# A change to a kernel

A Trainium2 kernel in raw Bass. Each change is traced through the code before it is run; then its result is given, and at the end why.

## The inputs

From the reference program:

~~~python
kernel_name = 'mk_flamingo_gated_d2_seqx_r8_f527b0'
~~~

The reference program's inputs, by name, type and shape:

~~~text
x: float32 [8, 256, 128]
ctx_1024: float32 [8, 256, 128]
itok_BxS_0_255: int32 [8, 256]
g_xattn: float32 [2]
g_ffn: float32 [2]
L0_xattn_igate_kernel: float32 [384, 8]
L0_xattn_igate_bias: float32 [8]
L0_xattn_fgate_kernel: float32 [384, 8]
L0_xattn_fgate_bias: float32 [8]
L0_ffn_q_w: float32 [1024, 128]
L0_ffn_k_w: float32 [1024, 128]
L0_ffn_v_w: float32 [64, 128, 128]
L0_ffn_o_w: float32 [64, 128, 128]
L0_ffn_sel_v_w: float32 [64, 128]
L0_ffn_sel_o_w: float32 [64, 128]
L0_ffn_route_scale: float32 [1]
L1_xattn_Wqkv: float32 [4, 384, 128]
L1_xattn_bqkv: float32 [4, 384]
L1_xattn_Wo: float32 [4, 128, 128]
L1_xattn_bo: float32 [4, 128]
L1_xattn_Wq_c: float32 [4, 128, 128]
L1_xattn_Wkv_c: float32 [4, 256, 128]
L1_xattn_Wo_c: float32 [4, 128, 128]
L1_xattn_Wg: float32 [4, 512, 128]
L1_xattn_Wu: float32 [4, 512, 128]
L1_xattn_Wd: float32 [4, 128, 512]
L1_xattn_n1: float32 [4, 128]
L1_xattn_n2: float32 [4, 128]
L1_xattn_n3: float32 [4, 128]
L1_xattn_nf: float32 [128]
L1_ffn_ln_g: float32 [128]
L1_ffn_ln_b: float32 [128]
L1_ffn_Wr: float32 [128, 7]
L1_ffn_W1: float32 [7, 128, 512]
L1_ffn_W3: float32 [7, 128, 512]
L1_ffn_W2: float32 [7, 512, 128]
L1_ffn_W1s: float32 [128, 512]
L1_ffn_W3s: float32 [128, 512]
L1_ffn_W2s: float32 [512, 128]
~~~

## The kernel

This version passes the check below. Parts that the changes do not touch are left out, as marked.

~~~python
import concourse.bass as bass
from concourse import mybir
from contextlib import ExitStack
FP32 = mybir.dt.float32
BF16 = mybir.dt.bfloat16
R32 = mybir.dt.float32r
HIGH, LOW = 0, 1
HALVES = ((HIGH, HIGH), (HIGH, LOW), (LOW, HIGH), (LOW, LOW))
ALU = mybir.AluOpType
ACT = mybir.ActivationFunctionType
AX = mybir.AxisListType
P = 128
B, S, D = 8, 256, 128
TB = S // P
NT = B * TB
NTOK = B * S
# ... lines 17 to 19 left out
class Memory:
    def __init__(self, nc, stack):
        self.nc, self.stack = nc, stack
    def sb(self, name, shape, dtype=FP32):
        return self.stack.enter_context(self.nc.sbuf_tensor(name, shape, dtype))
    def bank(self, name, dtype=FP32, cols=512):
        return self.stack.enter_context(self.nc.psum_tensor(name, [P, cols], dtype))
    def sem(self, name):
        return self.stack.enter_context(self.nc.semaphore(name))
def load_inputs(nc, k, io):
    with ExitStack() as stack:
# ... lines 31 to 34 left out
        x_in, ctx_in, g_in = m.sem("x_in"), m.sem("ctx_in"), m.sem("g_in")
        const_made, transposed = m.sem("const_made"), m.sem("ctx_transposed")
# ... lines 37 to 69 left out
        def _(act):
            act.wait_ge(g_in, 32)
            nc.scalar.activation(k.gate[:], graw[:], ACT.Tanh)
            for c in range(4):
                act.wait_ge(transposed, 4 * c + 4)
                nc.scalar.activation(k.ctxT[:, 512 * c:512 * c + 512], banks[c][:], ACT.Copy)
# ... lines 76 to 123 left out
def mlstm(nc, k, io):
    NH, HD = 8, 16
    with ExitStack() as stack:
        m = Memory(nc, stack)
        XnT = m.sb("m_XnT", [P, NTOK])
        with ExitStack() as inner:
            layer_norm(nc, k, k.X, Memory(nc, inner).sb("m_Xn", [P, NT, D]), XnT, tag="m_")
        aT, enT = m.sb("aT", [P, NT, NH]), m.sb("enT", [P, NT, NH])
        neg_max2, sel2 = m.sb("neg_max2", [NH, 2, NTOK], R32), m.sb("sel2", [NH, NH, P], R32)
        with ExitStack() as inner:
            n = Memory(nc, inner)
            neg_max, sel = n.sb("neg_max", [NH, NTOK]), n.sb("sel", [NH, NH, P])
            mlstm_gates(nc, k, io, XnT, neg_max, aT, enT, sel)
            split_halves(nc, [(neg_max, neg_max2)], [(sel, sel2)], "m")
        HO = m.sb("HO", [P, NT, NH, HD + 1])
        mlstm_heads(nc, k, io, XnT, neg_max2, aT, sel2, HO)
        mlstm_finish(nc, k, enT, HO)
def mlstm_gates(nc, k, io, XnT, neg_max, aT, enT, sel):
    NH = 8
    with ExitStack() as stack:
# ... lines 144 to 146 left out
        IG, F, T, CS, A, M = (m.sb("g_" + n, [NH, NTOK]) for n in ("IG", "F", "T", "CS", "A", "M"))
        banks = [m.bank(f"gate_bank{i}") for i in range(8)]
        w_in, projected, pre_ready, abs_ready, log_ready = (m.sem("mg_" + n) for n in ("w_in", "projected", "pre_ready", "abs_ready", "log_ready"))
        a_ready, sum_ready, en_ready, transposed = (m.sem("mg_" + n) for n in ("a_ready", "sum_ready", "en_ready", "transposed"))
        block = stack.enter_context(nc.Block())
        @block.sync
        def _(sp):
            sp.dma_start(wi[:], io["L0_xattn_igate_kernel"].rearrange("(c p) n -> p c n", p=P)).then_inc(w_in, 16)
            sp.dma_start(wf[:], io["L0_xattn_fgate_kernel"].rearrange("(c p) n -> p c n", p=P)).then_inc(w_in, 16)
            sp.dma_start(bi[:], io["L0_xattn_igate_bias"].rearrange("(n a) -> n a", a=1)).then_inc(w_in, 16)
            sp.dma_start(bf[:], io["L0_xattn_fgate_bias"].rearrange("(n a) -> n a", a=1)).then_inc(w_in, 16)
        @block.gpsimd
        def _(pool):
            nc.gpsimd.memset(sel[:], 0.0)
            pool.drain()
            nc.gpsimd.affine_select(out=sel[:], in_=sel[:], compare_op=ALU.not_equal, fill=1.0,
                                    base=0, pattern=[[-1, NH], [0, P]], channel_multiplier=1)
        @block.tensor
        def _(pe):
            pe.wait_ge(w_in, 64)
            for c in range(4):
                for g, w in enumerate((wi, wf)):
                    for part, src in enumerate((XnT, k.ctxT, k.ctxT)):
                        last = nc.tensor.matmul(banks[4 * g + c][0:NH, :], w[:, part, :], src[:, 512 * c:512 * c + 512],
                                                start=part == 0, stop=part == 2)
                    last.then_inc(projected, 1)
            pe.wait_ge(a_ready, 1)
            pe.wait_ge(en_ready, 1)
            for t in range(NT):
                nc.tensor.transpose(banks[0][:, NH * t:NH * t + NH], A[:, P * t:P * t + P], k.ident[0:NH, 0:NH])
                last = nc.tensor.transpose(banks[1][:, NH * t:NH * t + NH], M[:, P * t:P * t + P], k.ident[0:NH, 0:NH])
            last.then_inc(transposed, 1)
        @block.scalar
        def _(act):
            for c in range(4):
                act.wait_ge(projected, 2 * c + 2)
                nc.scalar.activation(IG[:, 512 * c:512 * c + 512], banks[c][0:NH, :], ACT.Identity, bias=bi[:, 0:1])
                nc.scalar.activation(F[:, 512 * c:512 * c + 512], banks[4 + c][0:NH, :], ACT.Identity, bias=bf[:, 0:1]).then_inc(pre_ready, 1)
            act.wait_ge(abs_ready, 1)
            nc.scalar.activation(T[:], T[:], ACT.Exp, scale=-1.0)
            act.drain()
            nc.scalar.activation(T[:], T[:], ACT.Ln, bias=k.ones[0:NH, 0:1]).then_inc(log_ready, 1)
            act.wait_ge(sum_ready, 1)
            nc.scalar.activation(M[:], CS[:], ACT.Exp, scale=-1.0).then_inc(en_ready, 1)
        @block.vector
        def _(dve):
            dve.wait_ge(pre_ready, 4)
            nc.vector.scalar_tensor_tensor(T[:], F[:], -1.0, F[:], ALU.mult, ALU.max).then_inc(abs_ready, 1)
            dve.wait_ge(log_ready, 1)
            nc.vector.scalar_tensor_tensor(F[:], F[:], 0.0, T[:], ALU.min, ALU.subtract)
            dve.drain()
            for b in range(B):
                row = slice(S * b, S * b + S)
                nc.vector.tensor_tensor_scan(CS[:, row], k.ones[0:NH, 0:S], F[:, row], 0.0, ALU.mult, ALU.add)
            dve.drain()
            nc.vector.tensor_tensor(A[:], IG[:], CS[:], ALU.subtract).then_inc(a_ready, 1)
            dve.drain()
            for b in range(B):
                row = slice(S * b, S * b + S)
                nc.vector.tensor_tensor_scan(M[:, row], A[:, row], A[:, row], -3e38, ALU.max, ALU.max)
            dve.drain()
            nc.vector.tensor_scalar(neg_max[:], M[:], -1.0, None, ALU.mult)
            nc.vector.tensor_tensor(CS[:], CS[:], M[:], ALU.add).then_inc(sum_ready, 1)
            dve.wait_ge(transposed, 1)
            nc.vector.tensor_copy(aT[:].rearrange("p t h -> p (t h)"), banks[0][:, 0:NT * NH])
            nc.vector.tensor_copy(enT[:].rearrange("p t h -> p (t h)"), banks[1][:, 0:NT * NH])
def split_halves(nc, pairs, exact, tag):
    with ExitStack() as stack:
        high_ready = Memory(nc, stack).sem(tag + "_high_ready")
        block = stack.enter_context(nc.Block())
        @block.scalar
        def _(act):
            for src, dst in pairs:
                nc.scalar.activation(dst[:, HIGH, :], src[:], ACT.Copy).then_inc(high_ready, 1)
            for src, dst in exact:
                nc.scalar.activation(dst[:], src[:], ACT.Copy)
        @block.vector
        def _(dve):
            for i, (src, dst) in enumerate(pairs):
                dve.wait_ge(high_ready, i + 1)
                nc.vector.tensor_tensor(dst[:, LOW, :], src[:], dst[:, HIGH, :].bitcast(FP32), ALU.subtract)
def mlstm_heads(nc, k, io, XnT, neg_max2, aT, sel2, HO):
    NH, HD = 8, 16
# ... lines 230 to 245 stand in the diff
            sp.dma_start(k.v_w[:], io["L0_ffn_v_w"].rearrange("e d p -> d e p")).then_inc(k.experts_in, 16)
# ... lines 247 to 265 stand in the diff
                        for i, (kh, qh) in enumerate(HALVES):
                            last = nc.tensor.matmul(sc[h % 2][:, at:at + n], k16[:, h, kh, keys:keys + P], q16[:, h, qh, first:first + n],
                                                    start=i == 0, stop=i == len(HALVES) - 1)
                    last.then_inc(scored, 1)
                    for first, at, n in ((0, 0, S), (P, S, P)):
                        for half in (HIGH, LOW):
                            nc.tensor.matmul(ex[h % 2][:, at:at + n], sel2[:, h, :], neg_max2[:, half, bass.ds(b * S + first, n)], start=half == HIGH, stop=False)
                        last = nc.tensor.matmul(ex[h % 2][:, at:at + P], k.identb[:], k.causalb[:, 1, :], start=False, stop=True)
                    last.then_inc(exponents, 1)
                scores(0)
                for h in range(NH):
                    if h + 1 < NH:
                        scores(h + 1)
                    pe.wait_ge(weighted, b * NH + (h + 1))
                    c = CT[:, h % 2, :]
                    v = lambda jt: k.ctx_ones[:, bass.ds(b * TB + jt, 1), h, :].rearrange("p a d -> p (a d)")
                    o = lambda t: ob[:, (t * NH + h) * (HD + 1):(t * NH + h + 1) * (HD + 1)]
                    nc.tensor.matmul(o(0), c[:, 0:P], v(0), start=True, stop=True)
                    nc.tensor.matmul(o(1), c[:, P:S], v(0), start=True, stop=False)
                    nc.tensor.matmul(o(1), c[:, S:W], v(1), start=False, stop=True).then_inc(summed, 1)
                pe.wait_ge(stored, b + 1)
        @block.scalar
        def _(act):
            with act.Fori(0, B) as b:
                nc.scalar.activation(a_now[:], aT[:, bass.ds(b * TB, TB), :], ACT.Copy)
                act.drain()
                for h in range(NH):
                    act.wait_ge(exponents, b * NH + (h + 1))
                    if h >= 2:
                        act.wait_ge(weighted, b * NH + (h - 1))
                    nc.scalar.activation(DT[:, h % 2, 0:S], ex[h % 2][:, 0:S], ACT.Exp, bias=a_now[:, 0, h:h + 1])
                    nc.scalar.activation(DT[:, h % 2, S:W], ex[h % 2][:, S:W], ACT.Exp, bias=a_now[:, 1, h:h + 1]).then_inc(decayed, 1)
                act.wait_ge(summed, b * NH + NH)
                nc.scalar.activation(HO[:, bass.ds(b * TB, TB), :, :].rearrange("p t h d -> p (t h d)"), ob[:, 0:TB * NH * (HD + 1)], ACT.Copy).then_inc(stored, 1)
        @block.vector
        def _(dve):
            with dve.Fori(0, B) as b:
                for h in range(NH):
                    dve.wait_ge(decayed, b * NH + (h + 1))
                    if h >= 2:
                        dve.wait_ge(summed, b * NH + (h - 1))
                    nc.vector.scalar_tensor_tensor(CT[:, h % 2, :], sc[h % 2][:, 0:W], HD ** -0.5, DT[:, h % 2, :],
                                                   ALU.mult, ALU.mult).then_inc(weighted, 1)
def mlstm_finish(nc, k, enT, HO):
    NH, HD = 8, 16
    G = NT * NH
    with ExitStack() as stack:
        m = Memory(nc, stack)
        den, ms, rms = m.sb("den", [P, G]), m.sb("ms", [P, G]), m.sb("rms", [P, G])
        Hn, SQ = m.sb("Hn", [P, G, HD]), m.sb("SQ", [P, G, HD])
        ms_ready, rms_ready = m.sem("ms_ready"), m.sem("rms_ready")
        block = stack.enter_context(nc.Block())
        ho = HO[:].rearrange("p t h d -> p (t h) d")
        @block.vector
        def _(dve):
            nc.vector.scalar_tensor_tensor(den[:], ho[:, :, HD], -1.0, ho[:, :, HD], ALU.mult, ALU.max)
            dve.drain()
            nc.vector.tensor_tensor(den[:], den[:], enT[:].rearrange("p t h -> p (t h)"), ALU.max)
            dve.drain()
            nc.vector.tensor_scalar(den[:], den[:], 1e-6, None, ALU.add)
            dve.drain()
            nc.vector.reciprocal(den[:], den[:])
            dve.drain()
            nc.vector.tensor_tensor(Hn[:], ho[:, :, 0:HD], den[:].unsqueeze(2).broadcast_to([P, G, HD]), ALU.mult)
            dve.drain()
            nc.vector.tensor_tensor(SQ[:], Hn[:], Hn[:], ALU.mult)
            dve.drain()
            nc.vector.tensor_reduce(ms[:], SQ[:], AX.X, ALU.add)
            dve.drain()
            nc.vector.tensor_scalar(ms[:], ms[:], 1.0 / HD, 1e-6, ALU.mult, ALU.add).then_inc(ms_ready, 1)
            dve.wait_ge(rms_ready, 1)
            nc.vector.tensor_tensor(Hn[:], Hn[:], rms[:].unsqueeze(2).broadcast_to([P, G, HD]), ALU.mult)
            dve.drain()
            x = k.X[:].rearrange("p t d -> p (t d)")
            nc.vector.scalar_tensor_tensor(x, Hn[:].rearrange("p g d -> p (g d)"), k.gate[:, 0:1], x, ALU.mult, ALU.add)
        @block.gpsimd
        def _(pool):
            pool.wait_ge(ms_ready, 1)
            nc.gpsimd.tensor_tensor(rms[:], ms[:], k.minus_half[:, 0:G], ALU.pow).then_inc(rms_ready, 1)
def top_two(nc, dve, p, one1, one2, m1, m2, scratch, first, rev, groups, n):
# ... lines 346 to 362 left out
def switch_head(nc, k, io):
    NH, E = 8, 8
    with ExitStack() as stack:
        m = Memory(nc, stack)
        Xn, XnT = m.sb("s_Xn", [P, NT, D]), m.sb("s_XnT", [P, NTOK])
        layer_norm(nc, k, k.X, Xn, XnT, tag="s_")
        G = m.sb("router_gates", [P, NT, 2, NH, E])
        QK = m.sb("QK", [P, NH, P])
        with ExitStack() as inner:
            switch_gates(nc, k, io, Memory(nc, inner), XnT, G, QK)
        switch_attention(nc, k, io, XnT, G, QK, Xn)
# ... lines 374 to 378 left out
def switch_gates(nc, k, io, m, XnT, G, QK):
    NH, E = 8, 8
# ... lines 381 to 389 left out
    w_in, sel_t, sel_c, qk_made, logits, exped = (m.sem("sg_" + n) for n in ("w_in", "sel_t", "sel_c", "qk_made", "logits", "exped"))
# ... lines 391 to 399 left out
    def _(pe):
# ... lines 401 to 403 left out
        for t in range(NT):
            nc.tensor.matmul(banks[t // 4][:, t % 4 * P:t % 4 * P + P], XnT[:, P * t:P * t + P], selT[:],
# ... lines 406 to 441 left out
def switch_attention(nc, k, io, XnT, G, QK, out):
    NH, E = 8, 8
    STEPS = 4 * NH
    with ExitStack() as stack:
# ... lines 446 to 452 left out
        sem = lambda n: m.sem("sa_" + n)
        xb_ready, z_made, z_copied, scored, maxed = (sem(n) for n in ("xb_ready", "z_made", "z_copied", "scored", "maxed"))
        exped, turned, turn_copied, ctx_made, ctx_copied = (sem(n) for n in ("exped", "turned", "turn_copied", "ctx_made", "ctx_copied"))
        pair_made, product_made, halved, product_free, values_ready = (sem(n) for n in ("pair_made", "product_made", "halved", "product_free", "values_ready"))
        block = stack.enter_context(nc.Block())
        @block.tensor
        def _(pe):
            pe.wait_ge(k.experts_in, k.EXPERTS_IN)
            with pe.Fori(0, B) as b:
# ... lines 462 to 464 left out
                def scores(h):
# ... lines 466 to 468 left out
                    last.then_inc(scored, 1)
# ... lines 470 to 503 left out
        def _(act):
            with act.Fori(0, B) as b:
                nc.scalar.activation(xb[:], XnT[:, bass.ds(b * S, S)], ACT.Copy).then_inc(xb_ready, 1)
# ... lines 507 to 527 left out
        def _(dve):
            dve.sem_inc(product_made, 2)
            with dve.Fori(0, B) as b:
                def find_max(h):
                    dve.wait_ge(scored, b * NH + (h + 1))
# ... lines 533 to 542 left out
                def gated_values(h):
                    for t in range(TB):
                        gated(4 * h - 2 + t if h else t, G[:, bass.ds(b * TB + t, 1), 0, h, :].rearrange("p a e -> p (a e)"))
                find_max(0)
                gated_values(0)
                for h in range(NH):
# ... lines 549 to 553 left out
                    for t in range(TB):
                        nc.vector.tensor_scalar(wo[:, t, :], G[:, bass.ds(b * TB + t, 1), 1, h, :].rearrange("p a e -> p (a e)"),
# ... lines 556 to 562 left out
        def _(pool):
            pool.sem_inc(product_free, 2)
            with pool.Fori(0, B) as b:
                for n in range(STEPS):
# ... lines 567 to 576 left out
                    y = out[:, bass.ds(b * TB + t, 1), :].rearrange("p a d -> p (a d)")
# ... lines 578 to 595 left out
class DecoderConstants:
    def __init__(self, m):
        self.cos, self.sin = m.sb("cos", [P, S]), m.sb("sin", [P, S])
        self.rot = m.sb("rot", [P, P])
        self.spread = m.sb("spread", [P, 2, 2, 4, P], R32)
# ... lines 601 to 604 left out
def decoder_constants(nc, k, io, c):
    SCALE = 8 ** -0.5
    with ExitStack() as stack:
# ... lines 608 to 612 left out
        loaded, iota_made = m.sem("dc_loaded"), m.sem("dc_iota_made")
# ... lines 614 to 654 left out
def decoder_layers(nc, k, io, c, XX):
    NH, HD, PAIRS = 16, 8, B // 2
    HG, ROWS = 4, 32
    ONE = 2 * HD
    SCALE = HD ** -0.5
# ... lines 660 to 668 left out
    with ExitStack() as stack:
# ... lines 670 to 676 left out
        qs, ks = rows("qs", [P, 4, S], R32), [rows("ks", [P, 4, S], R32), rows("ks_memory", [P, 4, S], R32)]
        V = rows("V", [P, TB, NH * P], R32)
        OT, o, oT = rows("OT", [P, 4, S]), rows("o", [P, TB, D]), rows("oT", [P, S])
        qk, turned_sin = m.sb("d_qk", [P, 2, S]), m.sb("d_turned_sin", [P, 2, S])
        kc, vc = m.sb("d_kc", [P, 2, S]), m.sb("d_vc", [P, 2, TB * D])
        qc, vf = m.sb("d_qc", [P, S]), m.sb("d_vf", [P, TB * D])
        halves = m.sb("d_halves", [P, 2, 2, S], R32)
# ... lines 684 to 686 left out
        prob, probT = m.sb("d_prob", [P, 2, 512]), m.sb("d_probT", [P, 4, 2, 512], R32)
# ... lines 688 to 691 left out
        sem = lambda n: m.sem("dl_" + n)
        both = lambda n: [sem(n + str(r)) for r in range(2)]
        w_in, w_read, w_turned, w_ready, zeros_set = (sem(n) for n in ("w_in", "w_read", "w_turned", "w_ready", "zeros_set"))
        ss_ready, r_ready, h_ready, h_turned, hT_ready = (both(n) for n in ("ss_ready", "r_ready", "h_ready", "h_turned", "hT_ready"))
        qk_made, qk_biased, qk_turned, roped = (both(n) for n in ("qk_made", "qk_biased", "qk_turned", "roped"))
        mem_ready, memory_made, memory_in, memory_halved = (sem(n) for n in ("mem_ready", "memory_made", "memory_in", "memory_halved"))
# ... lines 698 to 700 left out
        scored, maxed, exped, turned, high_ready, low_ready, attended, O_copied = (
            sem(n) for n in ("scored", "maxed", "exped", "turned", "high_ready", "low_ready", "attended", "O_copied"))
# ... lines 703 to 718 left out
        def _(sp):
            with sp.Fori(0, LAYERS) as l:
                sp.wait_ge(w_read, l + 1)
                def load(at, n, name, cols):
                    w = io["L1_xattn_" + name][bass.ds(l, 1)]
# ... lines 724 to 737 left out
        def _(pe):
# ... lines 739 to 741 left out
            with pe.Fori(0, LAYERS) as l:
# ... lines 743 to 772 left out
                def turn_qk(it, r, banks):
                    pe.wait_ge(qk_biased[r], it + 1)
                    nc.tensor.matmul(banks[1][:], c.rot[:], qk[:].rearrange("p c s -> p (c s)"), start=True, stop=True).then_inc(qk_turned[r], 1)
# ... lines 776 to 789 left out
                def pair(bp, last_pair):
# ... lines 791 to 879 left out
                    def scores(turn, n):
# ... lines 881 to 884 left out
                        for t, keys_n, col in TILES[kind]:
# ... lines 886 to 890 left out
                            else:
                                last = nc.tensor.matmul(A[n % 2][:, col:col + keys_n], k.identb[:],
                                                        c.blocked[:, bass.ds(bp * (2 * TB) + (r * TB + t), 1), :].rearrange("p a s -> p (a s)"),
                                                        start=False, stop=True)
                        last.then_inc(scored, 1)
                    def weighted(turn, n):
# ... lines 897 to 910 left out
                    for turn in range(4):
                        kind = TURNS[turn][1]
                        for n in range(NH):
# ... lines 914 to 922 left out
                            if at >= 2:
                                weighted((at - 2) // NH, (at - 2) % NH)
                            steps_after(turn, n)
                    def last_weighted():
                        for n in (NH - 2, NH - 1):
                            pe.wait_ge(low_ready, it * (4 * NH) + (3 * NH + n + 1))
                            weighted(3, n)
# ... lines 930 to 938 left out
                with pe.Fori(0, PAIRS - 1) as bp:
# ... lines 940 to 942 left out
        def _(act):
            act.sem_inc(O_copied, 1)
            with act.Fori(0, LAYERS) as l:
# ... lines 946 to 948 left out
                nc.scalar.activation(norm_w[:], c.norms[:, :, bass.ds(l, 1)].rearrange("p n a -> p (n a)"), ACT.Copy)
                nc.scalar.activation(bias[:], c.bias_qk[:, bass.ds(l, 1), :].rearrange("p a n -> p (a n)"), ACT.Copy)
# ... lines 951 to 960 left out
                def copy_qk(it, r, bank):
                    act.wait_ge(qk_made[r], it + 1)
                    nc.scalar.activation(qk[:, 0, :], bank[:, 0:S], ACT.Identity, scale=SCALE, bias=bias[:, 0:1])
                    nc.scalar.activation(qk[:, 1, :], bank[:, S:2 * S], ACT.Identity, bias=bias[:, 1:2]).then_inc(qk_biased[r], 1)
# ... lines 965 to 974 left out
                def pair(bp, last_pair):
# ... lines 976 to 1036 left out
                    nc.scalar.activation(mem[:], k.ctxT[:, bass.ds(bp * (2 * S), 2 * S)], ACT.Copy).then_inc(mem_ready, 1)
# ... lines 1038 to 1060 left out
                with act.Fori(0, PAIRS - 1) as bp:
# ... lines 1062 to 1064 left out
        def _(pool):
# ... lines 1066 to 1068 left out
            def split(dst, src, shape):
# ... lines 1070 to 1073 left out
            def split_values(it, r, kind):
# ... lines 1075 to 1080 left out
                for kt in range(TB):
                    nc.gpsimd.tensor_tensor(value_slots(r, kt, 0, HD), by_place(src[:, P * kt:P * kt + P]), one, ALU.mult)
                pool.drain()
                for kt in range(TB):
                    last = nc.gpsimd.tensor_tensor(value_slots(r, kt, HD, HD), by_place(src[:, P * kt:P * kt + P]),
                                                   value_slots(r, kt, 0, HD).bitcast(FP32), ALU.subtract)
                last.then_inc(values_ready[r], 1)
            def first(it, r):
                split_values(it, r, SELF)
                pool.wait_ge(roped[r], it + 1)
                split(lambda half: halves[:, :, half, :], qk[:], [P, 2, S]).then_inc(halved[r], 1)
            def pair(it, last_pair):
# ... lines 1093 to 1095 left out
                split(lambda half: halves[:, :, half, :], kc[:], [P, 2, S]).then_inc(memory_halved, 1)
                for r in range(2):
# ... lines 1098 to 1100 left out
                    split(lambda half: halves[:, QUERIES, half, :], qc[:], [P, S]).then_inc(halved[r], 1)
# ... lines 1102 to 1106 left out
            with pool.Fori(0, LAYERS) as l:
                root(l * PAIRS, 0, 0)
                first(l * PAIRS, 0)
                with pool.Fori(0, PAIRS - 1) as bp:
# ... lines 1111 to 1113 left out
        def _(dve):
# ... lines 1115 to 1121 left out
            with dve.Fori(0, LAYERS) as l:
                def row(bp, r):
                    return XX[:, bass.ds(bp * (2 * TB) + r * TB, TB), :]
# ... lines 1125 to 1138 left out
                def rope(it, r, bank):
# ... lines 1140 to 1142 left out
                    nc.vector.tensor_tensor(qk[:], qk[:], wide(c.cos[:]), ALU.mult)
                    dve.drain()
                    nc.vector.tensor_tensor(qk[:], qk[:], turned_sin[:], ALU.add).then_inc(roped[r], 1)
# ... lines 1146 to 1150 left out
                def pair(bp, last_pair):
                    it = l * PAIRS + bp
                    def normalise(r, a):
                        dve.wait_ge(O_turned[r], it * 2 + (a + 1))
                        wide = [G[t][:].rearrange("p (n w) -> p n w", w=ROWS) for t in range(TB)]
                        of_heads = lambda t, first: wide[t][:, :, first:first + HD].rearrange("p (j q) d -> p j q d", j=4)
# ... lines 1157 to 1160 left out
                        for t in range(TB):
                            nc.vector.tensor_tensor(by_place(proj[:, t]), by_place(proj[:, t]), of_heads(t, HD), ALU.add)
                        dve.drain()
                        for t in range(TB):
                            last = nc.vector.tensor_tensor(by_place(o[r][:, t]), by_place(proj[:, t]),
                                                           rec[:, t].rearrange("p (j q) -> p j q", j=4).unsqueeze(3).broadcast_to([P, 4, 4, HD]), ALU.mult)
                        last.then_inc(o_ready[r], 1)
                    def add_out(r, a):
                        dve.wait_ge(projected[r], it * 2 + (a + 1))
                        y = G[1][:, 0:TB * D].rearrange("p (t d) -> p t d", t=TB)
                        if a == SELF:
                            nc.vector.tensor_tensor(proj[:], y, c.bias_o[:, bass.ds(l, 1), :].broadcast_to([P, TB, D]), ALU.add)
# ... lines 1173 to 1221 left out
                    def find_max(turn, n):
                        kind = TURNS[turn][1]
                        dve.wait_ge(scored, it * (4 * NH) + (turn * NH + n + 1))
# ... lines 1225 to 1253 left out
                nc.vector.tensor_copy(bias_v[:], c.bias_v[:, bass.ds(l, 1), :].rearrange("p a d -> p (a d)"))
# ... lines 1255 to 1258 left out
                with dve.Fori(0, PAIRS - 1) as bp:
                    pair(bp, False)
                pair(PAIRS - 1, True)
def decoder_end(nc, k, c, XX):
    with ExitStack() as stack:
        m = Memory(nc, stack)
        SQ, ss, r = m.sb("e_SQ", [P, NT, D]), m.sb("e_ss", [P, NT]), m.sb("e_r", [P, NT])
        ss_ready, r_ready = m.sem("e_ss_ready"), m.sem("e_r_ready")
# ... lines 1267 to 1284 left out
def moe(nc, k, io):
    with ExitStack() as stack:
        m = Memory(nc, stack)
        hT = m.sb("f_hT", [P, NTOK])
# ... lines 1289 to 1292 left out
        with ExitStack() as inner:
            n = Memory(nc, inner)
            loaded = n.sem("f_loaded")
# ... lines 1296 to 1314 left out
def moe_router(nc, k, hT, wr, weight):
    E = 7
    with ExitStack() as stack:
# ... lines 1318 to 1323 left out
        before, beforeb, allb = m.sb("r_before", [P, P]), m.sb("r_beforeb", [P, P], BF16), m.sb("r_allb", [P, P], BF16)
        total, through = m.sb("r_total", [P, 2 * NT, E]), m.sb("r_through", [P, 2 * NT, E])
        lb, rb, tb = m.bank("r_logit_bank"), m.bank("r_rank_bank"), m.bank("r_total_bank")
        made, logits, diff_ready, exp_ready, one_ready, ranked = (m.sem("r_" + n) for n in ("made", "logits", "diff_ready", "exp_ready", "one_ready", "ranked"))
# ... lines 1328 to 1383 left out
def moe_experts(nc, k, io, hT, weight, acc):
    E, F, N = 8, 4, 512
    CH = NTOK // N
    STEPS = 2 * CH
    with ExitStack() as stack:
# ... lines 1389 to 1392 left out
        w_in = [m.sem("x_w_in0"), m.sem("x_w_in1")]
        made, tanhed, acted, y_made, scaled, added = (m.sem("x_" + n) for n in ("made", "tanhed", "acted", "y_made", "scaled", "added"))
        block = stack.enter_context(nc.Block())
        @block.sync
        def _(sp):
            with sp.Fori(0, E // 2) as e2:
                for s in range(2):
                    e = e2 * 2 + s
                    sp.wait_ge(added, e * CH + CH)
                    sp.dma_start(W1[:, s], io["experts_W1"][bass.ds(e, 1)].rearrange("a d (f p) -> d (a f) p", p=P)).then_inc(w_in[s], 16)
                    sp.dma_start(W3[:, s], io["experts_W3"][bass.ds(e, 1)].rearrange("a d (f p) -> d (a f) p", p=P)).then_inc(w_in[s], 16)
                    sp.dma_start(W2[:, s], io["experts_W2"][bass.ds(e, 1)].rearrange("a (f p) d -> p (a f) d", p=P)).then_inc(w_in[s], 16)
        @block.tensor
        def _(pe):
            with pe.Fori(0, E // 2) as e2:
# ... lines 1408 to 1430 left out
        def _(act):
            with act.Fori(0, E // 2) as e2:
# ... lines 1433 to 1436 left out
        def _(dve):
            dve.sem_inc(acted, 2)
            dve.sem_inc(scaled, 2)
            with dve.Fori(0, E // 2) as e2:
# ... lines 1441 to 1448 left out
                def weigh(i):
# ... lines 1450 to 1452 left out
                    nc.vector.tensor_tensor(scaled_y[:, i % 2], Y[i % 2][:].rearrange("p (t d) -> p t d", t=4),
                                            weight[:, 4 * c:4 * c + 4, bass.ds(e2 * 2 + s, 1)].broadcast_to([P, 4, D]), ALU.mult).then_inc(scaled, 1)
# ... lines 1455 to 1460 left out
        def _(pool):
            nc.gpsimd.memset(acc[:], 0.0)
            pool.drain().then_inc(added, 2 * CH)
            with pool.Fori(0, E // 2) as e2:
# ... lines 1465 to 1468 left out
class Kept:
    EXPERTS_IN = 32
    def __init__(self, nc, stack):
        m = Memory(nc, stack)
        self.X = m.sb("X", [P, NT, D])
        self.ctxT = m.sb("ctxT", [P, NTOK])
# ... lines 1475 to 1480 left out
        self.norm_sems = [m.sem("norm_" + n) for n in ("var_ready", "rstd_ready", "normed", "transposed")]
        self.norms = self.norms_turned = 0
def build(nc, io, out):
    with ExitStack() as stack:
        k = Kept(nc, stack)
        load_inputs(nc, k, io)
        with ExitStack() as inner:
            m = Memory(nc, inner)
            k.v_w, k.o_w, k.experts_in = m.sb("v_w", [P, 64, P]), m.sb("o_w", [P, 64, P]), m.sem("experts_in")
# ... lines 1490 to 1494 left out
def store(nc, k, out):
    with ExitStack() as stack:
        stored = Memory(nc, stack).sem("out_stored")
        block = stack.enter_context(nc.Block())
        @block.sync
        def _(sp):
            sp.dma_start(out.rearrange("b (t p) d -> p (b t) d", p=P), k.X[:]).then_inc(stored, 16)
            sp.wait_ge(stored, 16)
# ... lines 1503 to 1539 left out
~~~

## The check

Each version is built for the chip and then run in the instruction-level simulator with its race detector on. The run must end, and the outputs must be finite and agree with the reference within bounds. A version can fail by a data race, a semaphore race, a deadlock, NaN or inf, wrong values, a read of memory that it has not written, or a refusal by the build. The simulator fills memory that was never written with NaN and refuses most reads of bytes that still belong to an earlier tile.

## Change 1, to the kernel above

~~~diff
--- before.py
+++ after.py
@@ -230,16 +230,18 @@
     W = S + P
     with ExitStack() as stack:
         m = Memory(nc, stack)
-        XnT2, ctxT2 = m.sb("XnT2", [P, 2, NTOK], R32), m.sb("ctxT2", [P, 2, NTOK], R32)
-        split_halves(nc, [(XnT, XnT2), (k.ctxT, ctxT2)], [], "qk")
-        q16, k16 = m.sb("q16", [HD, NH, 2, S], R32), m.sb("k16", [HD, NH, 2, S], R32)
+        qk2 = m.sb("qk2", [P, 4, NTOK], R32)
+        split_halves(nc, [(XnT, qk2[:, 0:2, :]), (k.ctxT, qk2[:, 2:4, :])], [], "qk")
+        qk16 = m.sb("qk16", [HD, NH, 4, S], R32)
+        q16, k16 = qk16[:, :, 0:2, :], qk16[:, :, 2:4, :]
         a_now = m.sb("a_now", [P, TB, NH])
         DT, CT = m.sb("DT", [P, 2, W]), m.sb("CT", [P, 2, W])
         sc = [m.bank(f"mh_sc{i}") for i in range(2)]
         ex = [m.bank(f"mh_ex{i}") for i in range(2)]
         ob = m.bank("mh_out")
-        split, scored, exponents, decayed, weighted, summed, stored = (
-            m.sem("mh_" + n) for n in ("split", "scored", "exponents", "decayed", "weighted", "summed", "stored"))
+        brought = [m.sem(f"mh_brought{h}") for h in range(NH)]
+        scored, exponents, decayed, weighted, summed, stored = (
+            m.sem("mh_" + n) for n in ("scored", "exponents", "decayed", "weighted", "summed", "stored"))
         block = stack.enter_context(nc.Block())
         @block.sync
         def _(sp):
@@ -247,19 +249,19 @@
             sp.dma_start(k.o_w[:], io["L0_ffn_o_w"].rearrange("e p d -> p e d")).then_inc(k.experts_in, 16)
         @block.gpsimd
         def _(pool):
-            def bring(b):
+            def bring(b, h):
+                pool.dma_start(qk16[:, h, :, :], qk2[HD * h:HD * h + HD, :, bass.ds(b * S, S)]).then_inc(brought[h], 16)
+            for h in range(NH):
+                bring(0, h)
+            with pool.Fori(1, B) as b:
                 for h in range(NH):
-                    pool.dma_start(q16[:, h, :, :], XnT2[HD * h:HD * h + HD, :, bass.ds(b * S, S)]).then_inc(split, 16)
-                    pool.dma_start(k16[:, h, :, :], ctxT2[HD * h:HD * h + HD, :, bass.ds(b * S, S)]).then_inc(split, 16)
-            bring(0)
-            with pool.Fori(1, B) as b:
-                pool.wait_ge(scored, b * NH)
-                bring(b)
+                    pool.wait_ge(scored, b * NH + (h + 1 - NH))
+                    bring(b, h)
         @block.tensor
         def _(pe):
             with pe.Fori(0, B) as b:
-                pe.wait_ge(split, b * (32 * NH) + 32 * NH)
                 def scores(h):
+                    pe.wait_ge(brought[h], b * 16 + 16)
                     if h >= 2:
                         pe.wait_ge(weighted, b * NH + (h - 1))
                     for keys, first, at, n in ((0, 0, 0, S), (P, P, S, P)):
~~~

### Trace

1. The diff, hunk by hunk.
   - Hunk 1a: `XnT2` and `ctxT2` become one tensor `qk2` [P, 4, NTOK]. `split_halves` receives slices `qk2[:, 0:2, :]` and `qk2[:, 2:4, :]`.
   - Hunk 1b: `q16` and `k16` become views of `qk16` [HD, NH, 4, S].
   - Hunk 1c: semaphore `split` goes, and eight semaphores `brought[h]` come.
   - Hunk 2a: `bring(b, h)` is one DMA of [16, 4, 256] instead of two of [16, 2, 256], with one wait on `scored` per head.
   - Hunk 2b: the tensor queue loses its wait at the top of a batch and gains `pe.wait_ge(brought[h], b * 16 + 16)` in `scores(h)`.

2. Space. Before, `XnT2` and `ctxT2` took 2 × 2048 × 4 = 16 KiB per partition each, 32 KiB together. `qk2` takes 4 × 2048 × 4 = 32 KiB. `q16` and `k16` took 8 × 2 × 256 × 4 = 16 KiB each, and `qk16` takes 32 KiB. There is no growth.

3. Can `split_halves` work on a slice? It writes `dst[:, HIGH, :]` and reads `dst[:, HIGH, :].bitcast(FP32)`. With `dst = qk2[:, 0:2, :]`, index 0 is plane 0 and index 1 is plane 1. With `qk2[:, 2:4, :]` the planes are 2 and 3. Indexing a view with an integer already occurs in printed code: `ho` is a rearranged view and `ho[:, :, HD]` indexes it. The width is 2048 on both sides of the copy and the subtract, and the innermost step is one element. The tensor still has the dtype R32.

4. Who writes `qk2` before the first DMA reads it? The scalar queue writes planes 0 and 2, each with an increment of `high_ready`. The vector queue waits for 1 and then 2, and writes planes 1 and 3. All four planes are covered over all 2048 columns. The work stands in a Block of its own, which closes inside `split_halves`, before the Block of `mlstm_heads` opens. This is the same boundary that separated writing `XnT2` from reading it, and neither side of it moved.

5. Plane order across the DMA. The source `qk2[HD * h:HD * h + HD, :, bass.ds(b * S, S)]` is [16, 4, 256], as is the destination `qk16[:, h, :, :]`.
   - Planes 0 and 1 are X high and low; they land in `qk16` planes 0 and 1, which are `q16[:, :, 0:2]`.
   - Planes 2 and 3 are context high and low; they land in planes 2 and 3, which are `k16` planes 0 and 1.
   - The matmul reads `k16[:, h, kh, keys:keys + P]` as stationary and `q16[:, h, qh, first:first + n]` as moving. With `HIGH = 0` and `LOW = 1`, each pair of `HALVES` names the intended half.
   - A swap of query and key would give wrong values, but the slice bounds 0:2 and 2:4 agree at both ends.

6. DMA legality. Both sides take their partitions from dim 0 (16 of them), and the later dims stay within the partition row. The runs are 1 KiB. The engine stays the Pool queue, and source and destination are both R32, so if this counts as a cast it is on the queue that the Trainium skill's page on DMA, bandwidth and descriptors asks for. The first batch emits 8 × 64 = 512 rows where it emitted 16 × 32 = 512 before. For h = 7 the source partitions are 112 to 127, within range.

7. Does `brought[h]` ever have two DMAs in flight? The same Trainium skill page warns that a shared semaphore can reach a count from a later DMA's early engines.
   - `bring(0, h)` raises `brought[h]` from 0 to 16. `bring(1, h)` is issued after `scored >= 8 + h + 1 - 8 = h + 1`.
   - That value comes from the last score matmul of head h in batch 0, which follows `pe.wait_ge(brought[h], 16)` in that queue. The first DMA has therefore landed in full.
   - Middle trip, b = 4, h = 3: the pool waits for `scored >= 32 - 4 = 28`, which is 3 × 8 + 4, head 3 of batch 3. The tensor queue had waited there for 64. The new DMA brings 80, and batch 4 waits for 4 × 16 + 16 = 80.
   - Last, b = 7, h = 7: the pool waits for 56, the end of batch 6. `brought[7]` goes from 112 to 128, and the wait is for 128.
   Every threshold is met only by a complete DMA; DMAs of other heads use other semaphores.

8. Does a DMA overwrite a head still being read? `scored` is incremented by `last`, the final matmul of two blocks of four pairings for that head. Matmuls complete in program order, as the Trainium skill's TensorE page states, so all reads of `qk16[:, h]` are finished then. The exponent matmuls that follow read `sel2`, `neg_max2`, `k.identb` and `k.causalb`, not `qk16`. Heads later than h are still being read while `bring(b, h)` writes, but each head owns a separate 4096-byte range (4 × 256 × 4), so no bytes are shared.

9. Is the order of `scored` fixed? `scores(0)` runs first, then `scores(h + 1)` for h from 0 to 6, giving 0 to 7 in order, one increment each, all on the tensor queue. Value b × 8 + h + 1 therefore names exactly one head. No other engine in the printed Block increments it.

10. Can the waits form a cycle? On the first trip all eight `bring(0, h)` go out unconditionally, so batch 0 runs. In batch 1, `scores(0)` needs `brought[0] >= 32`, which needs `scored >= 1`, long met. The pool walks heads in the order the tensor queue scores them. For h >= 2, `scores(h)` also waits on `weighted`, which depends on earlier heads only. `pe.wait_ge(stored, b + 1)` depends on `summed`, not on the pool. There is no cycle, and the pool's last wait of 56 is reached in batch 6.

11. The removed wait `split >= b * 256 + 256` covered every head of the batch. Its readers were the score matmuls alone, and each is now preceded by its own `brought[h]` wait on the same queue. `split` has no use left in the printed lines of this function. `sel2` and `neg_max2` come from earlier Blocks.

12. Semaphore supply: seven more than before, against the 256 on the core, of which some are reserved. The full total at this point includes left-out lines, but the printed live set is under two dozen. The threshold `b * NH + (h + 1 - NH)` has a constant from -7 to 0; with b >= 1 the value is at least 1, so it never goes negative. Nothing printed shows how a negative constant is lowered, and this is the one small unknown.

13. Weighing. The riskiest new access is the refill of `qk16[:, h]` while the tensor queue is still in batch b - 1. It is closed by `pool.wait_ge(scored, b * NH + (h + 1 - NH))`, whose increment sits on the last reader of that head. The reverse direction is closed by `pe.wait_ge(brought[h], b * 16 + 16)`. Plane mapping, counts and space agree, so the forecast is a pass.

Verdict before the run: it passes the check (chance of passing: 92 in 100).

### Result

The version passed the check.

## Why change 1 passed

A near version failed with a semaphore race:

~~~text
SemaphoreRace: PE (I-558) waits for semaphore $121 mh_split >= 16, which can be met by Pool (I-451) (incremented it to 16) and also by Pool (I-458) (incremented it to 128): on hardware the wait may pass after either.
~~~

From that version to this one:

~~~diff
--- before.py
+++ after.py
@@ -240,6 +240,7 @@
         ex = [m.bank(f"mh_ex{i}") for i in range(2)]
         ob = m.bank("mh_out")
-        split, scored, exponents, decayed, weighted, summed, stored = (
-            m.sem("mh_" + n) for n in ("split", "scored", "exponents", "decayed", "weighted", "summed", "stored"))
+        brought = [m.sem(f"mh_brought{h}") for h in range(NH)]
+        scored, exponents, decayed, weighted, summed, stored = (
+            m.sem("mh_" + n) for n in ("scored", "exponents", "decayed", "weighted", "summed", "stored"))
         block = stack.enter_context(nc.Block())
         @block.sync
@@ -250,5 +251,5 @@
         def _(pool):
             def bring(b, h):
-                pool.dma_start(qk16[:, h, :, :], qk2[HD * h:HD * h + HD, :, bass.ds(b * S, S)]).then_inc(split, 16)
+                pool.dma_start(qk16[:, h, :, :], qk2[HD * h:HD * h + HD, :, bass.ds(b * S, S)]).then_inc(brought[h], 16)
             for h in range(NH):
                 bring(0, h)
@@ -261,5 +262,5 @@
             with pe.Fori(0, B) as b:
                 def scores(h):
-                    pe.wait_ge(split, b * (16 * NH) + 16 * (h + 1))
+                    pe.wait_ge(brought[h], b * 16 + 16)
                     if h >= 2:
                         pe.wait_ge(weighted, b * NH + (h - 1))
~~~

The place most easily broken is how the tensor queue learns that one head's rows have landed while DMAs for other heads are in flight. `brought = [m.sem(f"mh_brought{h}") for h in range(NH)]` keeps it right: each semaphore has one DMA outstanding. From batch 1 on, `bring(b, h)` is issued only after `pool.wait_ge(scored, b * NH + (h + 1 - NH))`, and that increment sits on head h's last score matmul of batch b - 1, behind `pe.wait_ge(brought[h], b * 16 + 16)` for the earlier load. So the full 16 can come from one DMA only.

The near version put all heads on `split` and waited for `b * (16 * NH) + 16 * (h + 1)`. In batch 0 eight DMAs are in flight on one count. The message shows the wait for 16 met by Pool I-451, which raised it to 16, and also by I-458, which raised it to 128, seven increments later: likely head 0's and head 7's loads. The message says that the wait may pass after either; the DMA skill page says why: a shared count can be filled by a later DMA's early engines.

The earlier kernel also shared `split`, but waited once per batch for the total, `b * (32 * NH) + 32 * NH`, which needs every DMA issued so far.

On a chip. No chip run of this version is shown, and a pass in the simulator leaves that open.

The trace in hindsight. The forecast was right. Step 7 decided it, with step 8 closing the overwrite. Recounted: b = 4, h = 3 gives 28 on `scored`, and 80 on `brought[3]`; b = 7, h = 7 gives 56 and 128. The 512 rows of step 6 and the 4096-byte head range of step 8 also hold. Step 12 left open how a negative constant in the `scored` threshold is lowered; the pass settles that it builds and behaves in the simulator. Its semaphore total rested on left-out lines, and the pass settles that the supply sufficed for the build. Step 11's claim on `split` was rightly limited to printed lines.

To carry over. When a wait for a whole batch of DMAs is narrowed to a wait for one of them, check that its semaphore has no other DMA in flight, and that the next DMA on it is issued only after the earlier full count was waited for.
